# A change to a kernel

A Trainium2 kernel in raw Bass. Each change is traced through the code before it is run; then its result is given, and at the end why.

## The inputs

From the reference program:

~~~python
kernel_name = 'mk_gnn_ffn_d1_gnn_r16_9a5b85'
~~~

The reference program's inputs, by name, type and shape:

~~~text
x: float32 [3125, 256]
src: int32 [103125]
dst: int32 [103125]
L0_gnn_W_in: float32 [256, 256]
L0_gnn_b_in: float32 [256]
L0_gnn_W_out: float32 [256, 256]
L0_gnn_b_out: float32 [256]
L0_ffn_gamma: float32 [256]
L0_ffn_beta: float32 [256]
L0_ffn_Wr: float32 [256, 8]
L0_ffn_br: float32 [8]
L0_ffn_W1: float32 [8, 256, 512]
L0_ffn_b1: float32 [8, 512]
L0_ffn_W2: float32 [8, 512, 256]
L0_ffn_b2: float32 [8, 256]
~~~

## The kernel

This version passes the check below. Parts that the changes do not touch are left out, as marked.

~~~python
from contextlib import ExitStack
import concourse.bass as bass
from concourse import mybir
F32 = mybir.dt.float32
F16 = mybir.dt.float16
I32 = mybir.dt.int32
I16 = mybir.dt.int16
ALU = mybir.AluOpType
ACT = mybir.ActivationFunctionType
AX = mybir.AxisListType
ROUND = 1.5 * 2.0**23
def gnn_ffn(nc, x, src, dst, edges, W_inT, b_in, W_outT, b_out, gamma, beta, Wr, br, W1, b1, W2, b2, out):
    N, D = x.shape
    E = src.shape[0]
    NP = 125
    T = N // NP
    DK = D // 128
    WIN = 5
    NR = T // WIN
    Q = WIN * T
    SL = 2
    SLOTS = SL * NP
# ... lines 23 to 25 left out
    STEPS = 6
    PAIRS = [(t, min(2, T - t)) for t in range(0, T, 2)]
# ... lines 28 to 30 left out
    EARLY = T - WIN
    EC = E // NP
    assert N < 2**15 and EC % GRAN == 0
    assert N == NP * T and E % (GRAN * NP) == 0 and (E - SLOTS) % GRAN == 0
    NE, _, H = W1.shape
# ... lines 36 to 42 stand in the diff
    FU = 8
    FR = 4
# ... lines 45 to 53 left out
    y_dram = nc.dram_tensor("y_dram", (TOP * N, D), F32, kind="Internal").ap()
    xs_v = xs_dram.rearrange("(p t) f -> p t f", t=T)
    y_v = y_dram.rearrange("(k p t) f -> k p t f", k=TOP, t=T)
    out_v = out.rearrange("(p t) f -> p t f", t=T)
# ... lines 58 to 65 stand in the diff
        def sb(name, shape, dt):
            return ctx.enter_context(nc.sbuf_tensor(name, shape, dt))
        def sem(name):
            return ctx.enter_context(nc.semaphore(name))
# ... lines 70 to 72 left out
        v_a = sb("v_a", [128, T * 2 * D], F16)
        v_b = sb("v_b", [128, T * 2 * D], F16)
        ps = ctx.enter_context(nc.psum_tensor("ps", [128, 8, 512], F32))
        def over(buf, at, n, dt, parts=128):
            size = 4 if dt in (F32, I32) else 2
            assert at % size == 0
            v = buf[0:parts, at // 2:at // 2 + n * size // 2]
            return v if dt == F16 else v.bitcast(dt)
        def of_tile(flat, i, u, at, n):
            dt, size = flat.dtype, 2 if flat.dtype == F16 else 4
            tiles = flat.bitcast(mybir.dt.uint8).rearrange("p (i u b) -> p i u b", i=T // WIN, u=WIN)
            group = bass.ds(i, 1) if not isinstance(i, int) else slice(i, i + 1)
            return tiles[:, group, u, at * size:(at + n) * size].rearrange("p a b -> p (a b)").bitcast(dt)
        adj_w = adj[0:NP, 0:ADJ].rearrange("b (r q p) -> b r q p", r=NR, q=Q)
        va = v_a[0:NP, :].rearrange("p (t f) -> p t f", t=T)
        vb = v_b[0:NP, :].rearrange("p (t f) -> p t f", t=T)
# ... lines 89 to 96 stand in the diff
        covered = sb("covered", [1, 1], I32)
        at = (T - WIN) * T * NP * 2
        x_flat = over(adj, at, T * D, F32, NP)
        x_all = x_flat.rearrange("p (t f) -> p t f", t=T)
        at = 0
# ... lines 102 to 109 left out
        at = (WIN * T * NP * 2 + 3) // 4 * 4
# ... lines 111 to 113 left out
        at = digits_at
# ... lines 115 to 121 left out
        at = end
# ... lines 123 to 155 left out
        at = 0
# ... lines 157 to 166 left out
        x1 = adj[0:NP, :].bitcast(F32).rearrange("p (t r) -> p t r", t=T)[:, :, 0:D]
        XW = 2 * D
        EW = DK * H
        assert EW == HK * D and XW + 2 * EW + 2 * D <= REG
        ex8 = adj[:, :].bitcast(mybir.dt.uint8).rearrange("p (t r) -> p t r", t=T)
# ... lines 172 to 186 stand in the diff
        def taker(buf):
            used = [0]
            def take(n, dt, parts=128):
                v = over(buf, used[0], n, dt, parts)
                used[0] += (n * (4 if dt in (F32, I32) else 2) + 3) // 4 * 4
                assert used[0] <= (T * REG * 2 if buf is adj else T * 2 * D * 2), used
                return v
            return take
        fa = taker(v_a)
# ... lines 196 to 202 stand in the diff
        stats2 = fa(6, F32, NP)
        mv_t = fa(2, F32, NP)
        mv2 = fa(2 * T, F32, NP).rearrange("p (t s) -> p t s", s=2)
        ve2, sd2, rt2 = (fa(WIN, F32, NP) for _ in range(3))
        rr = fa(T, F32, NP)
        gb_max = fa(2, F32)
        gb_sq = fa(2, F32)
        xn_sq = fa(2, F32)
# ... lines 211 to 222 stand in the diff
        p_plus1 = fa(1, F32)
        w_top1, w_top2 = fa(T, F32, NP), fa(T, F32, NP)
# ... lines 225 to 232 stand in the diff
        xs_r = [xs_f[0:NP, j * 2 * D:(j + 1) * 2 * D] for j in range(3)]
        fb = taker(v_b)
        oh_pos = fb(T * TOP * 128, F16, NP).rearrange("p (n x c) -> p n x c", x=128, c=CB)
        oh1, oh2, tmp1, tmp2, both, sum_a, sum_b, pos = (fb(T * NE, F32, NP).rearrange("p (t e) -> p t e", t=T) for _ in range(8))
# ... lines 237 to 267 left out
        k_inv = fe(STEPS, F32, NP)
        deg_e = fe(T, F32, NP)
        term_e = fe(T * D, F32, NP).rearrange("p (t f) -> p t f", t=T)
        h_e = fe(T * D, F32, NP).rearrange("p (t f) -> p t f", t=T)
# ... lines 272 to 279 stand in the diff
        h_in = [sem(f"h_in{r}") for r in range(2)]
        h_out = [sem(f"h_out{r}") for r in range(3)]
# ... lines 282 to 289 stand in the diff
        out_sem = sem("out_sem")
        e_gathered = [sem(f"e_gathered{r}") for r in range(EU)]
        block = ctx.enter_context(nc.Block())
        HALVES = (slice(0, 112), slice(112, NP))
        RB = [0, 1, 2, 0, 1]
        DIGITS_AT, KEYS_AT, FIRST_AT = 2, 3, 5
        PRIOR = [(2, 0), (2, 0), (1, 0), (2, 1), (2, 1)]
        LAST = (STEPS - 1) * T
        def ring(d, u):
            return RB[(u - d) % WIN]
        def uses(i, u, d):
            w = (u - d) % WIN
            group = i + (u - d - w) // WIN
            return PRIOR[w][0] * group + PRIOR[w][1]
        def need(eng, s, value):
            if not (isinstance(value, int) and value <= 0):
                eng.wait_ge(s, value)
        def loaded(table, most):
            def load(j, eng):
                _, values = nc.values_load_multi_w_load_instructions(
# ... lines 310 to 312 left out
            return load
        experts = loaded(exp_of, NE - 1)
# ... lines 315 to 320 stand in the diff
        def first_groups(n):
            end = T if n == NPAIR + 2 else min(T, 2 * (n - FIRST_AT) + 2)
            return range(max(0, 2 * (n - FIRST_AT)), end)
        def win_cells(slot):
            return ps[:, 2 * slot:2 * slot + 2, :].rearrange("b k c -> b (k c)")[:, 0:WIN * 128]
        def key_block(r, which):
            in_bank = 8 // SL
            at = r % in_bank * SL * 128
# ... lines 329 to 333 left out
        def loop(eng, first, end, body):
            if end - first == 1:
                body(first)
            else:
                with eng.Fori(first, end) as i:
                    body(i)
        def step_groups(eng, s, t0, t1, tiles):
            first, end = t0 // WIN, t1 // WIN
            if s > 0:
                loop(eng, first, NE // 2, lambda i: tiles(i, True))
                first = NE // 2
            loop(eng, first, end, lambda i: tiles(i, False))
# ... lines 346 to 365 left out
        def _(sp):
            dst_v = dst.rearrange("(p e) -> p e", p=NP)
            for part in HALVES:
                sp.dma_start(dst_i32[part, :], dst_v[part, :]).then_inc(S["dst_in"], 16)
            for n, (t, m) in enumerate(PAIRS):
                sp.wait_ge(S["h_act"], tiles_to(n + 1))
                for part in HALVES:
                    sp.dma_start(h_v[part, t:t + m, :], h_f[n % 3][part, 0:m * D].rearrange("p (t f) -> p t f", t=m)).then_inc(h_out[n % 3], 16)
# ... lines 374 to 379 stand in the diff
                        if u == 0:
                            sp.wait_ge(S["h_used"], n + 2)
                        elif u > 1:
# ... lines 383 to 397 stand in the diff
                if has(0):
                    if u == 0:
                        sp.wait_ge(S["h_used"], n + 2)
                    elif u > 1:
                        sp.wait_ge(S["h_used"], n + 1)
                    sp.dma_start(h_ring[0:NP, u % 2, :],
                                 h_v[:, bass.ds(n, 1), :].rearrange("p a f -> p (a f)")).then_inc(h_in[u % 2], 16)
                if has(2):
                    sp.wait_ge(S["v_ready"], T + n - 1)
                    sp.dma_start(early_v[:, bass.ds(n - 2, 1), :].rearrange("p a f -> p (a f)"),
                                 v_early[ring(2, u)]).then_inc(early_out[ring(2, u)], 16)
            early_step(sp, early)
            for r, per in enumerate((2, 2, 1)):
                sp.wait_ge(early_out[r], 16 * per * (EARLY // WIN))
            sp.wait_ge(S["win_ps"], NR * T + 2)
            for part in HALVES:
                sp.dma_start(vb[part, 0:EARLY, :], early_v[part, 0:EARLY, :]).then_inc(S["early_back"], 16)
            step(0, EARLY, T)
# ... lines 416 to 424 stand in the diff
            sp.dma_start(br_bc, bc(br, NE)).then_inc(S["f_const"], 16)
            sp.dma_start(b1T, b1.rearrange("e (b h) -> h (e b)", h=128), allow_slow_non_contiguous=True).then_inc(S["f_const"], 16)
            def body(i, u, has):
                m = 5 * i + u
                n = LAST + m
                if has(0):
                    if u == 0:
                        sp.wait_ge(S["h_used"], n + 2)
# ... lines 433 to 441 stand in the diff
            last_step(sp, body)
            for r in range(FR):
                sp.wait_ge(y_out[r], 16 * (FT // FR))
            for i in range(NB):
                for part in HALVES:
                    sp.dma_start(y_in[i][0][part], y_v[0, part, i * WIN:(i + 1) * WIN, :]).then_inc(yc_in[0][i], 16)
            for i in range(NB):
                sp.wait_ge(S["comb_ok"], i + 1)
                for part in HALVES:
                    sp.dma_start(out_v[part, i * WIN:(i + 1) * WIN, :], x1[part, i * WIN:(i + 1) * WIN, :]).then_inc(out_sem, 16)
            sp.wait_ge(out_sem, 32 * NB)
        @block.gpsimd
        def _(pool):
# ... lines 455 to 464 left out
            g.partition_all_reduce(w_all3, w_abs, 128, bass.bass_isa.ReduceOp.max).then_inc(S["ball_ok"], 1)
            pool.wait_ge(S["start_ok"], 1)
            for r in range(NR):
# ... lines 468 to 473 stand in the diff
                pool.wait_ge(S["v_ready"], T * STEPS)
                for slot in range(3):
                    pool.wait_ge(h_out[slot], H_OUT[slot])
                g.dma_start(src_e, src.rearrange("(p e) -> p e", p=NP)).then_inc(S["e_in"], 16)
                g.dma_start(dst_i, dst.rearrange("(p e) -> p e", p=NP)).then_inc(S["e_in"], 16)
                g.dma_start(h_e, h_v).then_inc(S["e_in"], 16)
                g.dma_start(term_v, h_v).then_inc(S["e_rows"], 16)
# ... lines 481 to 486 left out
                with pool.Fori(0, STEPS) as s:
                    pool.wait_ge(S["e_rows"], s * 16 + 16)
                    pool.sem_inc(S["pool_turn"], 1)
                    for part in range(2):
                        with pool.Fori(0, EC // EU) as i:
                            for u in range(EU):
                                n = s * (2 * EC) + i * EU + (part * EC + u)
                                pool.wait_ge(S["e_mm"], n + 1)
                                pool.sem_inc(S["pool_turn"], 1)
                                g.tensor_copy(src_col[u], src_e[:, bass.ds(i * EU + u, 1)]).then_inc(S["e_col"], 1)
                                pool.wait_ge(S["e_col"], n + 1)
                                pool.sem_inc(S["pool_turn"], 1)
                                g.indirect_dma_start(rows_e[u], None, term_dram,
                                                     bass.IndirectOffsetOnAxis(ap=src_col[u], axis=0)).then_inc(e_gathered[u], 16)
                    pool.wait_ge(S["e_term"], s + 1)
                    pool.sem_inc(S["pool_turn"], 1)
# ... lines 503 to 508 stand in the diff
            g.memset(ones2, 1.0)
# ... lines 510 to 514 left out
            g.affine_select(out=ident2, in_=ident2, compare_op=ALU.not_equal, fill=1.0, base=0, pattern=[[-1, 128]], channel_multiplier=1)
# ... lines 516 to 534 stand in the diff
            g.iota(chunk16, [[CB, T * TOP // CB], [1, CB]], base=0, channel_multiplier=0,
                   allow_small_or_imprecise_dtypes=True).then_inc(S["rt_const"], 1)
            for r, per in enumerate((2, 2, 1)):
                pool.wait_ge(xs_out[r], 16 * per * NB)
            pool.wait_ge(S["idx_ok"], 1)
# ... lines 540 to 557 left out
        def _(act):
# ... lines 559 to 581 left out
            def features(n):
# ... lines 583 to 590 left out
                a.activation(va[:, t:t + m, 0:D], y.rearrange("p (t f) -> p t f", t=m), ACT.Copy,
                             scale=scale[0:NP, 0:1]).then_inc(S["hi_act"], 1)
            def window(r, i, u, slot=None):
# ... lines 594 to 596 left out
                row = bass.ds(r, 1) if not isinstance(r, int) else slice(r, r + 1)
# ... lines 598 to 614 left out
            def high(n0, s, i, u, bank):
                n = n0 + WIN * i + u
                act.wait_ge(S["tile_ps"], n + 1)
                act.wait_ge(S["v_ready"], T + n)
                a.activation(t_hi[0:NP, :], ps[0:NP, bank, 0:D], ACT.Copy,
                             scale=cinv[0:NP, s, bass.ds(WIN * i + u, 1)]).then_inc(S["hi_ok"], 1)
# ... lines 621 to 636 left out
                group(r)
# ... lines 638 to 663 stand in the diff
                if has(5):
                    act.wait_ge(S["xn2_ok"], m - 4)
                    need(act, xs_out[ring(5, u)], 16 * uses(i, u, 5))
                    a.activation(xs_r[ring(5, u)][:, 0:D], xn2[ring(5, u)], ACT.Copy, scale=xs_scale[0:NP, 0:1]).then_inc(S["xhi_ok"], 1)
                if has(0):
                    act.wait_ge(S["tile_ps"], n + 1)
                    act.wait_ge(S["h_used"], n + 2)
                    a.activation(t_hi[0:NP, :], ps[0:NP, RB[u], 0:D], ACT.Copy,
                                 scale=cinv[0:NP, STEPS - 1, bass.ds(m, 1)]).then_inc(S["hi_ok"], 1)
                if has(6):
# ... lines 674 to 693 stand in the diff
            for n in range(T * TOP // CB):
                act.wait_ge(S["rt_by_c"], n + 1)
                by_p = planes[:, n, 0:FT, :]
                a.activation(by_p, by_p, ACT.Copy, scale=p_plus1[0:NP, 0:1]).then_inc(S["rt_done"], 1)
            a.activation(gb_max, gb_max, ACT.Gelu)
            act.wait_ge(S["tables_ok"], 1)
# ... lines 700 to 724 left out
        def _(dve):
# ... lines 726 to 774 left out
            def normalise(n):
                t0, m = PAIRS[n]
# ... lines 777 to 852 left out
            half = SLOTS // 2
# ... lines 854 to 866 left out
            dve.sem_inc(S["h_used"], 2)
# ... lines 868 to 870 left out
            def early_low(i, u):
                dve.wait_ge(S["early_hi"], WIN * i + u + 1)
                v.tensor_tensor(v_early[RB[u]][:, D:2 * D], t_hi[0:NP, :], v_early[RB[u]][:, 0:D], ALU.subtract).then_inc(S["v_ready"], 1)
# ... lines 874 to 883 left out
            with dve.Fori(2, NR) as r:
# ... lines 885 to 899 stand in the diff
            v.drain().then_inc(S["cover_ok"], 1)
# ... lines 901 to 909 stand in the diff
                dve.wait_ge(S["e_in"], 48)
                v.tensor_copy(dst_e, dst_i)
                v.drain()
                with dve.Fori(0, STEPS) as s:
                    for part, (t0, count) in enumerate(PARTS):
# ... lines 915 to 920 left out
                        dve.wait_ge(S["e_rows"], s * 16 + 16)
# ... lines 922 to 931 left out
                    dve.sem_inc(S["e_term"], 1)
                dve.wait_ge(S["e_rows"], 16 * (STEPS + 2))
                v.memset(adj[:, :], 0.0)
                v.memset(v_b[:, :], 0.0)
# ... lines 936 to 955 stand in the diff
                v.tensor_tensor(gb_sq, gb_max, gb_max, ALU.mult)
# ... lines 957 to 960 left out
                v.tensor_scalar(xn_sq[:, 0:1], xn_sq[:, 0:1], 2.0, None, ALU.mult)
# ... lines 962 to 972 stand in the diff
                v.scalar_tensor_tensor(w_top[:, 0:NE], b1_all, 2.0, w_top[:, 0:NE], ALU.mult, ALU.add)
                v.drain()
                pow2(sh, ih, w_top[:, 0:NE], pow_i, pow_j)
                v.tensor_tensor(g2, ih, iw[:, NE:2 * NE], ALU.mult)
                v.drain().then_inc(S["wsc_ok"], 1)
            def body(i, u, has):
                m = 5 * i + u
                n = LAST + m
                def logits():
                    w = m - 8
                    dve.wait_ge(S["lg_ps"], w + 1)
                    v.tensor_tensor(lg[:, bass.ds(w, 1), :].rearrange("p a e -> p (a e)"), ps[0:NP, 6, 0:NE], br_bc[0:NP, :],
                                    ALU.add).then_inc(S["lg_ok"], 1)
                if has(8) and has(0):
# ... lines 987 to 995 stand in the diff
                    v.drain()
                    v.tensor_copy(mv2[:, bass.ds(m - 1, 1), :].rearrange("p a f -> p (a f)"), mv_t)
                    v.drain()
                if u == 0 and has(5):
                    v.tensor_scalar(ve2, mv2[:, bass.ds(5 * (i - 1), WIN), 1], 1 + 1e-5, 1e-5 ** 2, ALU.mult, ALU.add)
                    v.drain().then_inc(S["ve_ok"], 1)
                    dve.wait_ge(S["sd_ok"], i)
# ... lines 1003 to 1005 left out
                if has(5):
# ... lines 1007 to 1013 left out
                    v.tensor_tensor(xn2[ring(5, u)], xn2[ring(5, u)], ga_bc[0:NP, :], ALU.mult).then_inc(S["z_ok"], 1)
                if has(6):
                    w = m - 6
                    dve.wait_ge(S["xhi_ok"], w + 1)
                    xs = xs_r[ring(6, u)]
                    v.scalar_tensor_tensor(xs[:, D:2 * D], xn2[ring(6, u)], xs_scale[0:NP, 0:1], xs[:, 0:D],
# ... lines 1020 to 1032 stand in the diff
                                           ALU.mult, ALU.add).then_inc(S["psum_read"], 1)
                    v.drain()
                    if u % 2 == 0:
# ... lines 1036 to 1043 stand in the diff
            last_step(dve, body)
            v.drain()
            bte = [NP, T, NE]
            e8 = iota_e8[:, None, :].broadcast_to(bte)
# ... lines 1048 to 1068 left out
            v.tensor_reduce(per_p, both.rearrange("p t e -> p e t"), AX.X, ALU.add).then_inc(S["cnt_in"], 1)
# ... lines 1070 to 1126 left out
                v.tensor_tensor(by_c, by_p, along(chunk16, FT), ALU.mult).then_inc(S["rt_by_c"], 1)
# ... lines 1128 to 1195 left out
        def _(pe):
# ... lines 1197 to 1210 left out
            def transposed(n):
# ... lines 1212 to 1214 left out
                for b in range(DK):
                    for k in range(m):
                        at = (b * m + k) * NP
# ... lines 1218 to 1237 left out
            def key_transposes():
                pe.wait_ge(S["keys_ok"], 1)
                for r in range(NR):
                    for which, keys in enumerate((e_b, e_k)):
                        for k in range(SL):
                            at = r * SLOTS + k * NP
# ... lines 1244 to 1281 left out
                    last.then_inc(S["tile_ps"], 1)
# ... lines 1283 to 1288 left out
            def step(n0, s, source, t0, t1):
                def tiles(i):
                    for u in range(WIN):
                        t = WIN * i + u
                        n = n0 + t
                        pe.wait_ge(S["psum_read"], n + 1)
                        pe.wait_ge(S["v_ready"], T * (s + 1) - 1)
                        for a in range(T):
                            if a == T - 1:
                                pe.wait_ge(S["v_ready"], T * (s + 1))
                            last = te.matmul(ps[0:NP, u, :], of_tile(adj[0:NP, 0:ADJ], i, u, a * NP, NP),
                                             source[:, a, :], start=(a == 0), stop=(a == T - 1))
                        last.then_inc(S["tile_ps"], 1)
# ... lines 1302 to 1332 left out
            def body(i, u, has):
                m = 5 * i + u
                n = LAST + m
                if has(0):
# ... lines 1337 to 1340 left out
                    last.then_inc(S["tile_ps"], 1)
                if isinstance(i, int) and m == 0:
                    pe.wait_ge(S["pool_const"], 1)
                if has(6):
                    pe.wait_ge(S["xn2_ok"], m - 5)
                    need(pe, S["xnT_ok"], m - 6)
                    for b in range(DK):
                        last = te.transpose(ps[:, 4, b * 128:b * 128 + NP], xn2[ring(6, u)][:, b * 128:(b + 1) * 128], ident2[0:NP, 0:NP])
                    last.then_inc(S["xnT_ps"], 1)
# ... lines 1350 to 1356 stand in the diff
                    last.then_inc(S["lg_ps"], 1)
            last_step(pe, body)
            pe.wait_ge(S["cnt_in"], 1)
            te.matmul(ps[0:NP, 7, 0:NE], tri, per_p, start=True, stop=True)
            te.matmul(ps[:, 7, 8:8 + NE], ones2[0:NP, :], per_p, start=True, stop=True).then_inc(S["cnt_ok"], 1)
            for c in range(T * TOP):
                if c % CB == 0:
                    pe.wait_ge(S["rt_done"], c // CB + 1)
                last = te.matmul(ps[:, 0, 0:PL], oh_pos[:, c // CB, :, c % CB], planes[:, c // CB, :, c % CB],
# ... lines 1366 to 1372 stand in the diff
                if 2 <= j < 2 + LAG:
                    pe.wait_ge(S["xgT_ok"], j - 1)
                for b in range(2 * DK):
                    last = te.transpose(ps[:, r, :].bitcast(F16)[:, b * 128:(b + 1) * 128], x_g[u][:, b * 128:(b + 1) * 128], ident16)
                last.then_inc(S["xg_T"], 1)
            def hidden(j, b, home):
# ... lines 1379 to 1383 left out
                for n, (low, part) in enumerate(((0, 0), (0, 1), (1, 0))):
                    for k in range(DK):
                        at = k * H + b * 128
# ... lines 1387 to 1442 left out
        args.append(nc.dram_tensor(name, a.shape, mybir.dt.from_np(a.dtype), kind="ExternalInput").ap())
# ... lines 1444 to 1449 left out
~~~

## The check

Each version is built for the chip and then run in the instruction-level simulator with its race detector on. The run must end, and the outputs must be finite and agree with the reference within bounds. A version can fail by a data race, a semaphore race, a deadlock, NaN or inf, wrong values, a read of memory that it has not written, or a refusal by the build. The simulator fills memory that was never written with NaN and refuses most reads of bytes that still belong to an earlier tile.

## Change 1, to the kernel above

~~~diff
--- before.py
+++ after.py
@@ -36,7 +36,8 @@
     HK = H // 128
     TOP = 2
     WP = H // 128
-    assert DK * H == WP * D and STEPS - 2 == NE // 2 and WP <= WIN and NE // 2 < WIN
+    WH = DK * H // 2
+    assert DK * H == WP * D and STEPS - 2 == NE // 2 and WP <= WIN - 1 and NE // 2 < WIN and 2 * WH == HK * D
     FT = (TOP * N + NE * 127) // 128
     CB = 10
     assert T * TOP % CB == 0
@@ -58,8 +59,12 @@
     edge_rows = edges.rearrange("(j g) k -> j (g k)", g=GRAN)
     early_dram = nc.dram_tensor("early_dram", (N, 2 * D), F16, kind="Internal").ap()
     h_dram = nc.dram_tensor("h_dram", (N, D), F32, kind="Internal").ap()
+    hx_dram = nc.dram_tensor("hx_dram", (N, D), F32, kind="Internal").ap()
+    w16_dram = nc.dram_tensor("w16_dram", (NE * 2 * 128, 2 * WP * D), F16, kind="Internal").ap()
+    w16_v = w16_dram.rearrange("(e l k) (n w) -> e l k n w", e=NE, l=2, n=2)
     x_v = x.rearrange("(p t) f -> p t f", t=T)
     h_v = h_dram.rearrange("(p t) f -> p t f", t=T)
+    hx_v = hx_dram.rearrange("(p t) f -> p t f", t=T)
     early_v = early_dram.rearrange("(p t) f -> p t f", t=T)
     term_v = term_dram.rearrange("(p t) f -> p t f", t=T)
     with ExitStack() as ctx:
@@ -89,8 +94,12 @@
         cinv = sb("cinv", [128, STEPS, T], F32)
         h_ring = sb("h_ring", [128, 2, D], F32)
         t_hi = sb("t_hi", [128, D], F32)
-        w_piece = sb("w_piece", [128, D], F32)
-        w_max = sb("w_max", [128, 2 * NE * WP], F32)
+        w_hi16 = sb("w_hi16", [128, WH], F16)
+        w_max = sb("w_max", [128, 2 * NE * 2], F32)
+        w_top = sb("w_top", [128, 2 * NE], F32)[:, :]
+        w_all = sb("w_all", [128, 2 * NE], F32)[:, :]
+        sw = sb("sw", [128, 2 * NE], F32)[:, :]
+        iw = sb("iw", [128, 2 * NE], F32)[:, :]
         scale = sb("scale", [128, 2], F32)
         in_windows = sb("in_windows", [128, 1], F32)
         ones_col = sb("ones_col", [128, 1], F32)
@@ -172,15 +181,17 @@
         ex16 = adj[:, :].rearrange("p (t r) -> p t r", t=T)
         ex32 = adj[:, :].bitcast(F32).rearrange("p (t r) -> p t r", t=T)
         PARTS_W = ((0, 2), (1, 3))
-        PART_RAW = (3, 4)
         ex8_of = [adj[:, part * REG:T * REG].bitcast(mybir.dt.uint8).rearrange("p (t r) -> p t r", t=T - part) for part in PARTS_W[0]]
-        def w_part(part, low):
-            return ex16[:, part, XW + low * EW:XW + (low + 1) * EW].rearrange("p a w -> p (a w)")
         def w_block(part, layer, low, at, n):
             at = 2 * (XW + low * EW + at)
             return ex8_of[layer][:, bass.ds(part, 1), at:at + 2 * n].rearrange("p a w -> p (a w)").bitcast(F16)
-        def w_raw32(part):
-            return ex32[:, part, XW // 2:XW // 2 + EW].rearrange("p a w -> p (a w)")
+        def w_both(part):
+            return ex16[:, part, XW:XW + 2 * EW].rearrange("p a w -> p (a w)")
+        def w_spare(buf):
+            at = EARLY * 2 * D * 2
+            raw = [over(buf, at + k * WH * 4, WH, F32) for k in range(2)]
+            return raw, over(buf, at + 2 * WH * 4, WH, F16)
+        assert 2 * WH * 4 + WH * 2 <= WIN * 2 * D * 2
         def b2_part(part):
             at = XW // 2 + EW
             return ex32[:, part, at:at + D].rearrange("p a w -> p (a w)")
@@ -196,7 +207,7 @@
         ident2 = fa(128, F32)
         ident16 = fa(128, F16)
         ones2 = fa(128, F32)
-        bo_bc, ga_bc, be_bc = fa(D, F32), fa(D, F32), fa(D, F32)
+        ga_bc, be_bc = fa(D, F32), fa(D, F32)
         wr_sb = fa(DK * NE, F32).rearrange("k (b e) -> k b e", b=DK)
         br_bc = fa(NE, F32)
         lg = fa(T * NE, F32, NP).rearrange("p (t e) -> p t e", t=T)
@@ -211,12 +222,9 @@
         xs_scale = fa(2, F32)
         pow_i = fa(NE, I32)
         pow_j = fa(NE, I32)
-        sw, iw = fa(2 * NE, F32), fa(2 * NE, F32)
         sh, ih, g1, g2 = (fa(NE, F32) for _ in range(4))
-        w_top, w_all = fa(2 * NE, F32), fa(2 * NE, F32)
         b1T = fa(NE * HK, F32)
         b1_top, b1_all = fa(NE, F32), fa(NE, F32)
-        pow_w, pow_v = fa(2 * NE, I32), fa(2 * NE, I32)
         tri = fa(NP, F32, NP)
         iota_e8 = fa(NE, F32, NP)
         tile_row = fa(FT, F32)
@@ -225,8 +233,6 @@
         idx_g, idx_s = fa(FT, I32), fa(FT, I32)
         exp_of, part_of = (over(adj, ((T - 1) * REG + XW) * 2 + 4 * D * FR + n * 4 * FT, FT, I32)
                                       for n in range(2))
-        vfin = [fa(D, F32, NP) for _ in range(3)]
-        x_i = [fa(D, F32, NP) for _ in range(3)]
         xn2 = [fa(D, F32, NP) for _ in range(3)]
         xnT = fa(DK * NP, F32).rearrange("k (b p) -> k b p", b=DK)
         xs_f = fa(3 * 2 * D, F16)
@@ -272,8 +278,8 @@
         names = """dst_in w_in_in iotas ident_ok above_ok count_sum count_row_ok count_ok start_ok deg_ok scale_ok
             early_back early_hi gathered keys_ok keyT_ps keyT_q stats_ok std_ok bound_ok ball_ok xn_ok xT_ps xT_ok h_ps
             silu_ok hw_ps hi_act h_act v_ready oh_ready win_ps win_out tile_ps hi_ok psum_read h_used f_const pool_const bo_mat
-            xb_ok x1_ok ve_ok sd_ok z_ok xn2_ok xnT_ps xnT_ok lg_ps lg_ok xhi_ok xs_ok piece_in piece_used
-            b2_in w_top_ok w_all_ok w_hi w_lo wsc_ok ex_in ex_ok cnt_in cnt_ok rt_const rt_by_c rt_done tables_ok tok_ps idx_ok
+            ve_ok sd_ok z_ok xn2_ok xnT_ps xnT_ok lg_ps lg_ok xhi_ok xs_ok piece_in piece_used piece_hi w16_out
+            b2_in w_in w_top_ok w_all_ok b1_top_ok b1_all_ok wsc_ok hx_ok ex_in ex_ok cnt_in cnt_ok rt_const rt_by_c rt_done tables_ok tok_ps idx_ok
             pool_turn cover_sum cover_ps cover_ok term_ok e_const e_in e_col e_oh e_mm e_acc e_read e_term e_rows
             xg_T xgT_ok ffn_h gelu_ok hs_ok ffn_y y_ok y2_ok comb_ok""".split()
         S = {n: sem(n) for n in names}
@@ -282,8 +288,6 @@
         x_in = [sem(f"x_in{i}") for i in range(NB)]
         early_out = [sem(f"early_out{r}") for r in range(3)]
         xs_out = [sem(f"xs_out{r}") for r in range(3)]
-        xi_in = [sem(f"xi_in{r}") for r in range(3)]
-        w_raw_in = [sem(f"w_raw_in{layer}") for layer in range(2)]
         g_in = [sem(f"g_in{r}") for r in range(FU)]
         y_out = [sem(f"y_out{r}") for r in range(FR)]
         yc_in = [[sem(f"y{k}_in{i}") for i in range(NB)] for k in range(TOP)]
@@ -315,6 +319,16 @@
         parts = loaded(part_of, T - 3)
         def has_unit(i, u):
             return u > 0 and (not isinstance(i, int) or 1 <= i <= NE // 2)
+        def w_half(s, i, u):
+            e, half = bass.ds(2 * i + u // 2, 1), u % 2
+            if s % 2 == 1:
+                return W1[e, half * 128:half * 128 + 128, :].rearrange("a k h -> k (a h)"), "k (b h) -> k b h", 1
+            return W2[e, half * 256:half * 256 + 256, :].rearrange("a (b h) d -> h (a b) d", h=128), "k (b h) -> k b h", 2
+        def w16_half(s, i, u, low):
+            e, half = bass.ds(2 * i + u // 2, 1), u % 2
+            return w16_v[e, (s - 3):(s - 2), :, low, half * WH:(half + 1) * WH].rearrange("a b k w -> k (a b w)")
+        def step_dest(s):
+            return v_b if s % 2 == 0 else v_a
         H_OUT = [32 * len(range(slot, NPAIR, 3)) for slot in range(3)]
         def tiles_to(n):
             return min(T, 2 * n)
@@ -374,6 +388,13 @@
             for slot in range(3):
                 sp.wait_ge(h_out[slot], H_OUT[slot])
             def step(s, t0, t1):
+                raw, lo16 = w_spare(step_dest(s))
+                if s > 0:
+                    sp.wait_ge(S["tile_ps"], s * T)
+                def store(i, u):
+                    sp.wait_ge(S["piece_used"], (s - 1) * NE // 2 * WP + i * WP + (u + 3))
+                    sp.dma_start(w16_half(s, i, u, 0), w_hi16[:, :]).then_inc(S["w16_out"], 16)
+                    sp.dma_start(w16_half(s, i, u, 1), lo16).then_inc(S["w16_out"], 16)
                 def tiles(i, pieces):
                     for u in range(WIN):
                         n = s * T + WIN * i + u
@@ -383,15 +404,15 @@
                             sp.wait_ge(S["h_used"], n + 1)
                         sp.dma_start(h_ring[0:NP, u % 2, :],
                                      h_v[:, bass.ds(WIN * i + u, 1), :].rearrange("p a f -> p (a f)")).then_inc(h_in[u % 2], 16)
+                        if pieces and s > 2 and u >= 2:
+                            store(i, u - 2)
                         if pieces and u < WP:
-                            e = (s - 1) % 2 * NE // 2 + i
                             sp.wait_ge(S["piece_used"], (s - 1) * NE // 2 * WP + i * WP + (u + 1))
-                            if s <= 2:
-                                rows, cols = (u // 2) * 128, (u % 2) * D
-                                piece = W1[bass.ds(e, 1), rows:rows + 128, cols:cols + D]
-                            else:
-                                piece = W2[bass.ds(e, 1), u * 128:(u + 1) * 128, :]
-                            sp.dma_start(w_piece[:, :], piece.rearrange("a k h -> k (a h)")).then_inc(S["piece_in"], 16)
+                            piece, shape, b = w_half(s, i, u)
+                            to = raw[u % 2]
+                            sp.dma_start(to if b == 1 else to.rearrange(shape, b=b), piece).then_inc(S["piece_in"], 16)
+                        if pieces and s > 2 and u == WP:
+                            store(i, WP - 1)
                 step_groups(sp, s, t0, t1, tiles)
             def early(i, u, has):
                 n = WIN * i + u
@@ -416,9 +437,9 @@
             for s in range(1, STEPS - 1):
                 step(s, 0, T)
             sp.wait_ge(S["term_ok"], 1)
+            sp.wait_ge(S["hx_ok"], 48)
             def bc(v, n):
                 return bass.AP(v.tensor, 0, [[0, 128], [1, n]])
-            sp.dma_start(bo_bc, bc(b_out, D)).then_inc(S["f_const"], 16)
             sp.dma_start(ga_bc, bc(gamma, D)).then_inc(S["f_const"], 16)
             sp.dma_start(be_bc, bc(beta, D)).then_inc(S["f_const"], 16)
             sp.dma_start(wr_sb, Wr.rearrange("(b k) e -> k b e", k=128)).then_inc(S["f_const"], 16)
@@ -433,9 +454,18 @@
                     elif u > 1:
                         sp.wait_ge(S["h_used"], n + 1)
                     sp.dma_start(h_ring[0:NP, u % 2, :],
-                                 h_v[:, bass.ds(m, 1), :].rearrange("p a f -> p (a f)")).then_inc(h_in[u % 2], 16)
-                    need(sp, S["x1_ok"], m - 1)
-                    sp.dma_start(x_i[ring(0, u)], x_v[:, bass.ds(m, 1), :].rearrange("p a f -> p (a f)")).then_inc(xi_in[ring(0, u)], 16)
+                                 hx_v[:, bass.ds(m, 1), :].rearrange("p a f -> p (a f)")).then_inc(h_in[u % 2], 16)
+                if has_unit(i, u):
+                    e, layer = (u - 1) // 2, (u - 1) % 2
+                    part = bass.ds(WIN * i - WIN + PARTS_W[e][layer], 1)
+                    if u == 1:
+                        sp.wait_ge(S["tile_ps"], LAST + 5 * i)
+                        for k in range(2):
+                            row = b2[bass.ds(2 * i - 2 + k, 1), :].broadcast_to([128, D])
+                            sp.dma_start(b2_part(bass.ds(WIN * i - WIN + PARTS_W[k][0], 1)), row).then_inc(S["b2_in"], 16)
+                        sp.wait_ge(S["w16_out"], 32 * 2 * NE * 2)
+                    sp.dma_start(w_both(part), w16_v[bass.ds(2 * i - 2 + e, 1), layer:layer + 1, :, :, :].rearrange("a b k n w -> k (a b n w)")
+                                 ).then_inc(S["w_in"], 16)
                 if has(6):
                     sp.wait_ge(S["xs_ok"], m - 5)
                     sp.dma_start(xs_v[:, bass.ds(m - 6, 1), :].rearrange("p a f -> p (a f)"), xs_r[ring(6, u)]).then_inc(xs_out[ring(6, u)], 16)
@@ -468,6 +498,8 @@
                 g.indirect_dma_start(g_edges[:, r, :, :].rearrange("p s k -> p (s k)"), None, edge_rows,
                                      bass.IndirectOffsetOnAxis(ap=start_row[0:NP, r:r + 1], axis=0),
                                      ).then_inc(S["gathered"], 16)
+            pool.wait_ge(S["w_top_ok"], 1)
+            g.partition_all_reduce(w_all, w_top, 128, bass.bass_isa.ReduceOp.max).then_inc(S["w_all_ok"], 1)
             pool.wait_ge(S["cover_ok"], 1)
             fast = pool.value_load(covered[:, :], min_val=0, max_val=1)
             with pool.If(fast == 0):
@@ -503,6 +535,14 @@
                     g.dma_start(term_v, term_e).then_inc(S["e_rows"], 16)
                 pool.wait_ge(S["e_rows"], 16 * (STEPS + 1))
                 g.dma_start(h_v, term_e).then_inc(S["e_rows"], 16)
+                pool.wait_ge(S["e_rows"], 16 * (STEPS + 2))
+            for slot in range(3):
+                pool.wait_ge(h_out[slot], H_OUT[slot])
+            g.dma_start(hx_dram, h_dram).then_inc(S["hx_ok"], 16)
+            pool.wait_ge(S["hx_ok"], 16)
+            g.dma_start(hx_dram, x, max_dma_last_dim=8192, accum_op=ALU.add).then_inc(S["hx_ok"], 16)
+            pool.wait_ge(S["hx_ok"], 32)
+            g.dma_start(hx_dram, bass.AP(b_out.tensor, 0, [[0, N], [1, D]]), accum_op=ALU.add).then_inc(S["hx_ok"], 16)
             pool.wait_ge(S["term_ok"], 1)
             g.memset(ident2, 0.0)
             g.memset(ident16, 0.0)
@@ -516,19 +556,15 @@
             g.affine_select(out=ident16, in_=ident16, compare_op=ALU.not_equal, fill=1.0, base=0, pattern=[[-1, 128]], channel_multiplier=1)
             g.affine_select(out=tri, in_=tri, compare_op=ALU.is_gt, fill=0.0, base=0, pattern=[[1, NP]],
                             channel_multiplier=-1).then_inc(S["pool_const"], 1)
-            pool.wait_ge(S["f_const"], 96)
+            pool.wait_ge(S["f_const"], 80)
             def body(i, u, has):
                 m = 5 * i + u
-                if has(0):
-                    pool.wait_ge(xi_in[ring(0, u)], 16 * (uses(i, u, 0) + 1))
-                    g.tensor_tensor(x_i[ring(0, u)], x_i[ring(0, u)], bo_bc[0:NP, :], ALU.add).then_inc(S["xb_ok"], 1)
                 if has(5):
                     pool.wait_ge(S["z_ok"], m - 4)
                     g.tensor_tensor(xn2[ring(5, u)], xn2[ring(5, u)], be_bc[0:NP, :], ALU.add).then_inc(S["xn2_ok"], 1)
                 if isinstance(i, int) and m == WIN - 1:
-                    pool.wait_ge(S["w_top_ok"], 1)
-                    g.partition_all_reduce(w_all, w_top, 128, bass.bass_isa.ReduceOp.max)
-                    g.partition_all_reduce(b1_all, b1_top, 128, bass.bass_isa.ReduceOp.max).then_inc(S["w_all_ok"], 1)
+                    pool.wait_ge(S["b1_top_ok"], 1)
+                    g.partition_all_reduce(b1_all, b1_top, 128, bass.bass_isa.ReduceOp.max).then_inc(S["b1_all_ok"], 1)
             last_step(pool, body)
             pool.wait_ge(S["tile_ps"], LAST + T)
             g.iota(iota_xc, [[1, 128], [0, CB]], base=0, channel_multiplier=0, allow_small_or_imprecise_dtypes=True)
@@ -638,26 +674,27 @@
             high(0, 0, NR - 2, WIN - 1, early_bank(-1))
             early_high(NR - 2, WIN - 1)
             def step(n0, s, t0, t1):
-                def tiles(i):
+                raw, _ = w_spare(step_dest(s))
+                def tiles(i, pieces):
                     for u in range(WIN):
                         high(n0, s, i, u, u)
-                loop(act, t0 // WIN, t1 // WIN, tiles)
+                        if pieces and s > 2 and u < WP:
+                            count = (s - 1) * NE // 2 * WP + i * WP + u
+                            act.wait_ge(S["piece_in"], 16 * count + 16)
+                            need(act, S["w16_out"], 32 * count - 32 * NE * 2)
+                            a.activation(w_hi16[:, :], raw[u % 2], ACT.Copy,
+                                         scale=sw[:, bass.ds((s - 3) * NE + 2 * i + u // 2, 1)]).then_inc(S["piece_hi"], 1)
+                step_groups(act, s, t0, t1, tiles)
             step(0, 0, EARLY, T)
             for s in range(1, STEPS - 1):
+                if s == 3:
+                    act.wait_ge(S["wsc_ok"], 1)
                 step(s * T, s, 0, T)
             def body(i, u, has):
                 m = 5 * i + u
                 n = LAST + m
                 if isinstance(i, int) and m == WIN:
-                    act.wait_ge(S["wsc_ok"], 1)
-                if has_unit(i, u):
-                    e, layer = (u - 1) // 2, (u - 1) % 2
-                    unit = WP * (i - 1) + u - 1
-                    act.wait_ge(w_raw_in[layer], 16 * (2 * (i - 1) + e + 1))
-                    if u == WP:
-                        act.wait_ge(S["w_lo"], unit)
-                    a.activation(w_part(bass.ds(WIN * i - WIN + PARTS_W[e][layer], 1), 0), w_raw32(bass.ds(WIN * i - WIN + PART_RAW[layer], 1)),
-                                 ACT.Copy, scale=sw[:, bass.ds(layer * NE + 2 * i - 2 + e, 1)]).then_inc(S["w_hi"], 1)
+                    act.wait_ge(S["wsc_ok"], 2)
                 if u == 0 and has(5):
                     act.wait_ge(S["ve_ok"], i)
                     a.activation(sd2, ve2, ACT.Sqrt).then_inc(S["sd_ok"], 1)
@@ -674,20 +711,6 @@
                     act.wait_ge(S["xnT_ps"], m - 5)
                     need(act, S["lg_ps"], m - 6)
                     a.activation(xnT, ps[:, 4, 0:DK * 128].rearrange("k (b p) -> k b p", b=DK)[:, :, 0:NP], ACT.Copy).then_inc(S["xnT_ok"], 1)
-                if u == 0 and has_unit(i, 1):
-                    act.wait_ge(S["tile_ps"], n)
-                    for k in range(2):
-                        e = b2[bass.ds(2 * i - 2 + k, 1), :].broadcast_to([128, D])
-                        act.dma_start(b2_part(bass.ds(WIN * i - WIN + PARTS_W[k][0], 1)), e).then_inc(S["b2_in"], 16)
-                if u in (0, 2, 3) and has_unit(i, 1):
-                    for layer in ((0, 1) if u == 0 else (u - 2,)):
-                        if u > 0:
-                            act.wait_ge(S["w_lo"], WP * (i - 1) + layer + 1)
-                        e = bass.ds(2 * i - 2 + (u > 0), 1)
-                        weights = (W1[e, :, :].rearrange("a (b k) h -> k (a b) h", k=128) if layer == 0 else
-                                   W2[e, :, :].rearrange("a (b h) d -> h (a b) d", h=128))
-                        act.dma_start(w_raw32(bass.ds(WIN * i - WIN + PART_RAW[layer], 1)).rearrange("p (b w) -> p b w", b=DK if layer == 0 else HK),
-                                     weights).then_inc(w_raw_in[layer], 16)
             last_step(act, body)
             act.wait_ge(S["ex_in"], 1)
             a.activation(ex2, m2, ACT.Exp).then_inc(S["ex_ok"], 1)
@@ -885,15 +908,41 @@
                 group(r)
             early(NR - 2, WIN - 1)
             early_low(NR - 2, WIN - 1)
+            def pow2(scale_out, inv_out, square, pi, pj):
+                v.tensor_scalar(pi, square.bitcast(I32), 24, None, ALU.logical_shift_right)
+                v.drain()
+                v.tensor_scalar(pj, pi, -1.0, 203.0, ALU.mult, ALU.add)
+                v.tensor_scalar(pi, pi, 51.0, None, ALU.add)
+                v.drain()
+                v.tensor_scalar(scale_out.bitcast(I32), pj, 23, None, ALU.logical_shift_left)
+                v.tensor_scalar(inv_out.bitcast(I32), pi, 23, None, ALU.logical_shift_left)
+                v.drain()
+            def weight_scales():
+                dve.wait_ge(S["w_all_ok"], 1)
+                v.tensor_tensor(w_all, w_all, w_all, ALU.mult)
+                v.drain()
+                pow2(sw, iw, w_all, w_top.bitcast(I32), w_max[:, 0:2 * NE].bitcast(I32))
+                v.drain().then_inc(S["wsc_ok"], 1)
             def step(s, dest, t0, t1):
+                raw, lo16 = w_spare(step_dest(s))
                 def tiles(i, pieces):
                     for u in range(WIN):
+                        if s > 2 and not pieces and u == WIN - 1:
+                            dve.wait_ge(S["w16_out"], 32 * NE * 2 * (s - 2))
                         result(s, i, u, dest)
                         if pieces and u < WP:
                             count = (s - 1) * NE // 2 * WP + i * WP + u
-                            dve.wait_ge(S["piece_in"], 16 * count + 16)
-                            v.tensor_reduce(w_max[:, bass.ds(count, 1)], w_piece[:, :], AX.X, ALU.max,
-                                            apply_absolute_value=True).then_inc(S["piece_used"], 1)
+                            if s <= 2:
+                                dve.wait_ge(S["piece_in"], 16 * count + 16)
+                                v.tensor_reduce(w_max[:, bass.ds(count, 1)], raw[u % 2], AX.X, ALU.max,
+                                                apply_absolute_value=True).then_inc(S["piece_used"], 1)
+                            else:
+                                dve.wait_ge(S["piece_hi"], count - NE * 2 * 2 + 1)
+                                v.scalar_tensor_tensor(lo16, raw[u % 2], sw[:, bass.ds((s - 3) * NE + 2 * i + u // 2, 1)],
+                                                       w_hi16[:, :], ALU.mult, ALU.subtract).then_inc(S["piece_used"], 1)
+                    if s == 2 and not pieces:
+                        v.tensor_reduce(w_top, w_max[:, :].rearrange("p (e b) -> p e b", b=2), AX.X, ALU.max)
+                        v.drain().then_inc(S["w_top_ok"], 1)
                 step_groups(dve, s, t0, t1, tiles)
             dve.wait_ge(S["cover_ps"], 1)
             v.tensor_scalar(covered[:, :], ps[0:1, 7, 0:1], float(E), None, ALU.is_equal)
@@ -901,9 +950,11 @@
             fast = dve.value_load(covered[:, :], min_val=0, max_val=1)
             for r, per in enumerate((2, 2, 1)):
                 dve.wait_ge(early_out[r], 16 * per * (EARLY // WIN))
-            dve.sem_inc(S["piece_used"], 1)
+            dve.sem_inc(S["piece_used"], 2)
             step(0, vb, EARLY, T)
             for s in range(1, STEPS - 1):
+                if s == 3:
+                    weight_scales()
                 step(s, vb if s % 2 == 0 else va, 0, T)
             with dve.If(fast == 0):
                 dve.wait_ge(S["e_const"], 1)
@@ -936,20 +987,10 @@
                 v.memset(cinv[:, STEPS - 1, :], 0.0)
                 v.drain()
             v.drain().then_inc(S["term_ok"], 1)
-            def pow2(scale_out, inv_out, square, pi, pj):
-                v.tensor_scalar(pi, square.bitcast(I32), 24, None, ALU.logical_shift_right)
-                v.drain()
-                v.tensor_scalar(pj, pi, -1.0, 203.0, ALU.mult, ALU.add)
-                v.tensor_scalar(pi, pi, 51.0, None, ALU.add)
-                v.drain()
-                v.tensor_scalar(scale_out.bitcast(I32), pj, 23, None, ALU.logical_shift_left)
-                v.tensor_scalar(inv_out.bitcast(I32), pi, 23, None, ALU.logical_shift_left)
-                v.drain()
             def scales():
-                dve.wait_ge(S["f_const"], 96)
-                v.tensor_reduce(w_top, w_max[:, :].rearrange("p (e b) -> p e b", b=WP), AX.X, ALU.max)
+                dve.wait_ge(S["f_const"], 80)
                 v.tensor_reduce(b1_top, b1T.rearrange("p (e b) -> p e b", e=NE), AX.X, ALU.max, apply_absolute_value=True)
-                v.drain().then_inc(S["w_top_ok"], 1)
+                v.drain().then_inc(S["b1_top_ok"], 1)
                 v.tensor_reduce(gb_max[:, 0:1], ga_bc, AX.X, ALU.max, apply_absolute_value=True)
                 v.tensor_reduce(gb_max[:, 1:2], be_bc, AX.X, ALU.max, apply_absolute_value=True)
                 v.drain()
@@ -962,11 +1003,9 @@
                 v.tensor_scalar(xn_sq[:, 1:2], xn_sq[:, 1:2], 2.0 * D, None, ALU.mult)
                 v.drain()
                 pow2(xs_scale[:, 0:1], xs_scale[:, 1:2], xn_sq[:, 0:1], pow_i[:, 0:1], pow_j[:, 0:1])
-                dve.wait_ge(S["w_all_ok"], 1)
-                v.tensor_tensor(w_all, w_all, w_all, ALU.mult)
+                dve.wait_ge(S["b1_all_ok"], 1)
                 v.tensor_tensor(b1_all, b1_all, b1_all, ALU.mult)
                 v.drain()
-                pow2(sw, iw, w_all, pow_w, pow_v)
                 v.tensor_scalar(w_top[:, 0:NE], w_all[:, 0:NE], xn_sq[:, 1:2], 2.0 * D, ALU.mult, ALU.mult)
                 v.tensor_scalar(g1, iw[:, 0:NE], xs_scale[:, 1:2], None, ALU.mult)
                 v.drain()
@@ -987,9 +1026,6 @@
                     logits()
                 if has(1):
                     xt = x1[:, bass.ds(m - 1, 1), :].rearrange("p a f -> p (a f)")
-                    dve.wait_ge(S["xb_ok"], m)
-                    v.scalar_tensor_tensor(xt, vfin[ring(1, u)], scale[0:NP, 1:2], x_i[ring(1, u)], ALU.mult, ALU.add).then_inc(S["x1_ok"], 1)
-                    v.drain()
                     v.bn_stats(stats2, xt)
                     v.drain()
                     v.bn_aggr(mv_t, stats2)
@@ -1020,13 +1056,6 @@
                                            ALU.mult, ALU.subtract).then_inc(S["xs_ok"], 1)
                 if has(8) and not has(0):
                     logits()
-                if has_unit(i, u):
-                    e, layer = (u - 1) // 2, (u - 1) % 2
-                    part = bass.ds(WIN * i - WIN + PARTS_W[e][layer], 1)
-                    dve.wait_ge(S["w_hi"], WP * (i - 1) + u)
-                    v.scalar_tensor_tensor(w_part(part, 1), w_raw32(bass.ds(WIN * i - WIN + PART_RAW[layer], 1)),
-                                           sw[:, bass.ds(layer * NE + 2 * i - 2 + e, 1)], w_part(part, 0),
-                                           ALU.mult, ALU.subtract).then_inc(S["w_lo"], 1)
                 if has(0):
                     dve.wait_ge(S["hi_ok"], n + 1)
                     v.scalar_tensor_tensor(t_hi[0:NP, :], ps[0:NP, RB[u], D:2 * D], cinv[0:NP, STEPS - 1, bass.ds(m, 1)], t_hi[0:NP, :],
@@ -1036,8 +1065,8 @@
                         dve.wait_ge(h_in[0], 16 * (3 * ((STEPS - 1) * NB + i) + u // 2 + 1))
                     else:
                         dve.wait_ge(h_in[1], 16 * (2 * ((STEPS - 1) * NB + i) + u // 2 + 1))
-                    v.scalar_tensor_tensor(vfin[RB[u]], h_ring[0:NP, u % 2, :], scale[0:NP, 0:1], t_hi[0:NP, :],
-                                           ALU.mult, ALU.add).then_inc(S["h_used"], 1)
+                    v.scalar_tensor_tensor(x1[:, bass.ds(m, 1), :].rearrange("p a f -> p (a f)"), t_hi[0:NP, :], scale[0:NP, 1:2],
+                                           h_ring[0:NP, u % 2, :], ALU.mult, ALU.add).then_inc(S["h_used"], 1)
                     v.drain()
                 if isinstance(i, int) and m == WIN - 1:
                     scales()
@@ -1350,7 +1379,7 @@
                 if has(7):
                     pe.wait_ge(S["xnT_ok"], m - 6)
                     if isinstance(i, int) and m == 7:
-                        pe.wait_ge(S["f_const"], 96)
+                        pe.wait_ge(S["f_const"], 80)
                     need(pe, S["lg_ok"], m - 7)
                     for b in range(DK):
                         last = te.matmul(ps[0:NP, 6, 0:NE], xnT[:, b, :], wr_sb[:, b, :], start=(b == 0), stop=(b == DK - 1))
@@ -1366,7 +1395,7 @@
                                  start=(c == 0), stop=(c == T * TOP - 1))
             last.then_inc(S["tok_ps"], 1)
             pe.wait_ge(S["tables_ok"], 1)
-            pe.wait_ge(S["w_lo"], 2 * NE)
+            pe.wait_ge(S["w_in"], 16 * 2 * NE)
             def transposed(j):
                 u, r = j % FU, j % 2
                 pe.wait_ge(g_in[u], 16 * (j // FU + 1))
~~~

### Trace

1. The diff, hunk by hunk.
 - Asserts: `WH = DK * H // 2`, `WP <= WIN - 1`.
 - DRAM: `hx_dram`, `w16_dram`.
 - SBUF: `w_piece` goes; `w_hi16`, `w_top`, `w_all`, `sw`, `iw` come; `w_max` shrinks.
 - Views: `w_part`, `w_raw32` go; `w_both`, `w_spare` come. `w_spare` lies in the tail of `v_a`/`v_b`.
 - `fa` pool: `bo_bc`, `vfin`, `x_i` and the scale tensors go.
 - Semaphores: `piece_hi`, `w16_out`, `w_in`, `b1_top_ok`, `b1_all_ok`, `hx_ok` come; `xb_ok`, `x1_ok`, `w_hi`, `w_lo`, `xi_in`, `w_raw_in` go.
 - Sync queue: two raw halves per expert and layer, stores of the split halves, loads of `w_both`, `b2`, `hx_v`.
 - GpSimd: the earlier max over `w_top`, and accumulating DMAs into `hx_dram`.
 - ScalarE: the high half in steps 3 and 4.
 - VectorE: the maxima, the scales, the low half, `x1` written directly.
 - TensorE: waits of 80 on `f_const`, and 256 on `w_in`.

2. Constants. `STEPS - 2 == NE // 2` with `STEPS = 6` gives NE = 8. A W1 half is [128, H] and must fill WH = DK*H/2, so DK = 2 and D = 256. A W2 half is two blocks of D, which must equal WH = H, so H = 512, WP = 4, WH = 512. `XW + 2 * EW + 2 * D` is 512 + 2048 + 512 = 3072, which needs about T*NP per tile, so T is at least 25; at T = 30 the adjacency alone would be 225,000 bytes. Hence T = 25, NR = 5, EARLY = 20. The new assert holds: 2*512 = 4*256.

3. Space. The adjacency takes about 156,300 bytes, `v_a` and `v_b` 51,200, `h_ring` 2048, `t_hi` 1024, `w_hi16` 1024, `cinv` 600, `w_max` 128, the four new tensors 256, the small ones under 130. That is about 212,710 against about 212,800. The net growth is 1024 + 128 + 256 - 1024 - 256 = 128 bytes. The exact width of `adj` is left out; the sum gives no ground for a refusal.

4. Does `w_spare` overlap live tiles? It starts at tile 20 of the destination: `raw[0]` is tiles 20 and 21, `raw[1]` 22 and 23, `lo16` is tile 24, in all 5120 bytes, the asserted limit. Step s writes `v_b` if s is even, else `v_a`, as `step_dest` returns. The buffer was the source of step s-1, and `sp.wait_ge(S["tile_ps"], s * T)` holds the first load until those matmuls end. The raw halves are read in groups 0 to 3, before group 4 overwrites them. Only `lo16` is still read by a store, and the wait on `w16_out` at `u == WIN - 1` guards tile 24. This placement closes.

5. The piece ring, first trip of step 1. `dve.sem_inc(S["piece_used"], 2)` replaces an increment of 1. The Sync queue waits for `(s - 1) * NE // 2 * WP + i * WP + (u + 1)`.
 - Piece 0: 1 is needed and 2 is present, so it is issued into `raw[0]`.
 - Piece 1: 2 is needed and 2 is present; the h load at u = 1 has no wait. It is issued into `raw[1]` with nothing from VectorE.
 - Piece 2: 3 is needed, so piece 0 must have been consumed.
 Buffer reuse closes: piece c starts only after piece c-2 is consumed.

6. Is the arrival of a piece identified? Both DMAs do `.then_inc(S["piece_in"], 16)`, and VectorE waits `16 * count + 16`, that is 16 for piece 0. Pieces 0 and 1 are in flight together on this one semaphore. The Trainium skill on DMA says completion is not FIFO per issuing engine, and that with two DMAs in flight on one semaphore the wait for the first can pass on increments of the second, so each in-flight slot needs its own. Could the gate hide it? With the old count of 1, piece 1 needed 2 and so waited for piece 0's reduction; one DMA was in flight. With 2 it does not. A middle trip, i = 2, u = 1 (count 9): the gate is 10, met after eight consumptions, so piece 9 is issued while piece 8 may be pending. VectorE's wait of 144 for piece 8 can be filled in part by piece 9. The kernel's other rings have a semaphore per slot (`h_in[u % 2]`, `early_out[r]`, `g_in[u]`); `piece_in` does not. The reduction of `raw[0]` may therefore run before that half has landed.

7. The store chain at step 3. ScalarE's first piece has count = 2*8//2*4 = 32. It waits for `piece_in` at 528, then `need(act, S["w16_out"], 32 * count - 32 * NE * 2)` = 1024 - 512 = 512. Who can raise `w16_out` before that? Only `store`, and only for s > 2. `store(0, 0)` waits for `piece_used` at 32 + 3 = 35. After steps 1 and 2 it is 2 + 32 = 34. The next increment is VectorE's `scalar_tensor_tensor`, which waits `piece_hi` at count - 32 + 1 = 1, and `piece_hi` is raised by the very activation that stands behind the wait for 512. `need` skips only a plain integer not above zero; here `i` is the variable of a loop of four, and the value is positive. The base should pair with 32 pieces, as the offset of `piece_hi` does. ScalarE, VectorE and the Sync queue wait on each other for ever, if step 3 is reached.

8. Other counts. `w_max` has 32 columns, counts 0 to 31 in steps 1 and 2. `w_top` reads pairs, and its final reduction stands once, since only group 4 is without pieces. The total wait of 32*2*8*2 = 1024 on `w16_out` equals 32 pieces at 32. `w_in` gets 16 loads, so 256 is right. `f_const` loses one of six DMAs, so 80 is right.

9. The residual. `hx_dram` is copied, then x and `b_out` are added, each after a wait of the previous full count. Accumulation issued from GpSimd is what the Trainium skill allows, and the Sync queue waits for 48. `x1` at tile m is written after `hi_ok` n+1, which follows that tile's matmuls, so its adjacency bytes are free. The removed waits on `xb_ok` and `x1_ok` go with the removed `x_i` and `vfin`.

10. Weighing. Two faults stand. The cycle of step 7 is certain on any run that reaches step 3. The ambiguous wait of step 6 is present on the first trip of step 1, well before, since pieces 0 and 1 go out with nothing between them; a detector that orders waits by the increments that must have come first should report it there. Should it take DMAs of one queue as ordered, the run would hang instead. The forecast is a semaphore race on `piece_in`, with the deadlock on `w16_out` behind it.

Verdict before the run: it fails with a semaphore race (chance of passing: 2 in 100).

### Result

The version failed with a semaphore race.

~~~text
SemaphoreRace: DVE (I-21374) waits for semaphore $150 piece_in >= 16, which can be met by SP (I-249) (incremented it to 16) and also by SP (I-264) (incremented it to 32): on hardware the wait may pass after either.
~~~

## Trying a fix

Step 6: DVE I-21374 waits for 16 on `piece_in`, while SP I-249, which makes it 16, and SP I-264, which makes it 32, are likely pieces 0 and 1, in flight together. Each slot needs its own semaphore. Step 7's deadlock needs a base of 32 pieces on `w16_out`.

~~~diff
--- before.py
+++ after.py
@@ -279,5 +279,5 @@
             early_back early_hi gathered keys_ok keyT_ps keyT_q stats_ok std_ok bound_ok ball_ok xn_ok xT_ps xT_ok h_ps
             silu_ok hw_ps hi_act h_act v_ready oh_ready win_ps win_out tile_ps hi_ok psum_read h_used f_const pool_const bo_mat
-            ve_ok sd_ok z_ok xn2_ok xnT_ps xnT_ok lg_ps lg_ok xhi_ok xs_ok piece_in piece_used piece_hi w16_out
+            ve_ok sd_ok z_ok xn2_ok xnT_ps xnT_ok lg_ps lg_ok xhi_ok xs_ok piece_used piece_hi w16_out
             b2_in w_in w_top_ok w_all_ok b1_top_ok b1_all_ok wsc_ok hx_ok ex_in ex_ok cnt_in cnt_ok rt_const rt_by_c rt_done tables_ok tok_ps idx_ok
             pool_turn cover_sum cover_ps cover_ok term_ok e_const e_in e_col e_oh e_mm e_acc e_read e_term e_rows
@@ -289,4 +289,5 @@
         early_out = [sem(f"early_out{r}") for r in range(3)]
         xs_out = [sem(f"xs_out{r}") for r in range(3)]
+        piece_in = [sem(f"piece_in{r}") for r in range(2)]
         g_in = [sem(f"g_in{r}") for r in range(FU)]
         y_out = [sem(f"y_out{r}") for r in range(FR)]
@@ -411,5 +412,5 @@
                             piece, shape, b = w_half(s, i, u)
                             to = raw[u % 2]
-                            sp.dma_start(to if b == 1 else to.rearrange(shape, b=b), piece).then_inc(S["piece_in"], 16)
+                            sp.dma_start(to if b == 1 else to.rearrange(shape, b=b), piece).then_inc(piece_in[u % 2], 16)
                         if pieces and s > 2 and u == WP:
                             store(i, WP - 1)
@@ -681,6 +682,6 @@
                         if pieces and s > 2 and u < WP:
                             count = (s - 1) * NE // 2 * WP + i * WP + u
-                            act.wait_ge(S["piece_in"], 16 * count + 16)
-                            need(act, S["w16_out"], 32 * count - 32 * NE * 2)
+                            act.wait_ge(piece_in[u % 2], 16 * ((s - 1) * NE + 2 * i + u // 2) + 16)
+                            need(act, S["w16_out"], 32 * count - 32 * NE * 2 * 2)
                             a.activation(w_hi16[:, :], raw[u % 2], ACT.Copy,
                                          scale=sw[:, bass.ds((s - 3) * NE + 2 * i + u // 2, 1)]).then_inc(S["piece_hi"], 1)
@@ -934,5 +935,5 @@
                             count = (s - 1) * NE // 2 * WP + i * WP + u
                             if s <= 2:
-                                dve.wait_ge(S["piece_in"], 16 * count + 16)
+                                dve.wait_ge(piece_in[u % 2], 16 * ((s - 1) * NE + 2 * i + u // 2) + 16)
                                 v.tensor_reduce(w_max[:, bass.ds(count, 1)], raw[u % 2], AX.X, ALU.max,
                                                 apply_absolute_value=True).then_inc(S["piece_used"], 1)
~~~

A slot's next load waits for `piece_used` from the consumer of its previous piece, so each `piece_in` wait has one possible meeting. Each step adds eight pieces per slot, matching the new count. The `w16_out` wait starts at 0 and then asks for 32 per earlier piece. One semaphore is added, fewer than the change removed. The `hx_dram` accumulation and left-out lines remain the main risks. Chance of passing: 66 in 100.

The patched version passed the check.

The pass bears out the per-slot counts and the new `w16_out` base together; neither hunk was tested alone, step 7's hang was not seen, and the patched version was not run on a chip. The patch cures both faults. It gives up no overlap: two pieces can still be in flight, and the stores run as the change laid them out. "One semaphore is added" is the net count: `piece_in` becomes two.

## Why change 1 failed

The rule stands in the Trainium skill's DMA page: two DMAs in flight on one semaphore let the wait for the first pass early, so each slot needs its own. Before the change `sem_inc(S["piece_used"], 1)` kept one piece in flight. By that page a chip could reduce `raw[0]` before it has landed, so harm is possible there (not run).

For the second fault: a wait must not count increments that only work behind it can bring. At count 32 no store has run, so without an initial credit on `w16_out` the wait must ask for 0.

The trace in hindsight. The forecast before the run was right. Steps 5 and 6 decided it. The message settles step 10's doubt whether DMAs of one queue would count as ordered: the increments of these two on `piece_in` do not. Step 7's second fault recounts correctly, but that hang was not run. The patched version does not have it: `32 * count - 32 * NE * 2 * 2` is 0 at count 32. Steps 2 and 3 rest on left-out sizes of `adj` and its regions.

To carry over. When a change lets two DMAs be in flight together, as a larger initial credit of a ring does, check whether their completions share one semaphore. If they do, a wait that counts only the first can be met by increments of the second. Each slot then needs its own semaphore, unless the wait counts both in full, as the waits on `w16_out` do.
